# A change to a kernel

A Trainium2 kernel in raw Bass. Each change is traced through the code before it is run; then its result is given, and at the end why.

## The inputs

The reference program's inputs, by name, type and shape:

~~~text
x: float32 [6250, 128]
src: int32 [100000]
dst: int32 [100000]
edge_attr_32: float32 [100000, 32]
edge_weight: float32 [100000]
L0_gnn_W1: float32 [128, 128]
L0_gnn_b1: float32 [128]
L0_gnn_W2: float32 [128, 1]
L0_gnn_b2: float32 [1]
L0_gnn_W4: float32 [128, 128]
L0_gnn_b4: float32 [128]
L1_gnn_W0: float32 [128, 128]
L1_gnn_b0: float32 [128]
L1_gnn_W1: float32 [128, 128]
L1_gnn_b1: float32 [128]
L1_gnn_attention: float32 [2, 4, 32]
L1_gnn_scale: float32 [2, 4, 32]
L1_gnn_offset: float32 [2, 4, 32]
L2_gnn_Wq: float32 [128, 128]
L2_gnn_bq: float32 [128]
L2_gnn_Wk: float32 [128, 128]
L2_gnn_bk: float32 [128]
L2_gnn_Wv: float32 [128, 128]
L2_gnn_bv: float32 [128]
L2_gnn_We: float32 [32, 8]
L2_gnn_be: float32 [8]
L2_gnn_Wo: float32 [128, 128]
L2_gnn_bo: float32 [128]
L2_gnn_ln1_g: float32 [128]
L2_gnn_ln1_b: float32 [128]
L2_gnn_W1: float32 [128, 512]
L2_gnn_b1: float32 [512]
L2_gnn_W2: float32 [512, 128]
L2_gnn_b2: float32 [128]
L2_gnn_ln2_g: float32 [128]
L2_gnn_ln2_b: float32 [128]
L3_gnn_W1: float32 [128, 128]
L3_gnn_a_src1: float32 [4, 32]
L3_gnn_a_dst1: float32 [4, 32]
L3_gnn_b1: float32 [128]
L3_gnn_W2: float32 [128, 128]
L3_gnn_a_src2: float32 [4, 32]
L3_gnn_a_dst2: float32 [4, 32]
L3_gnn_b2: float32 [128]
~~~

## The kernel

This version passes the check below. Parts that the changes do not touch are left out, as marked.

~~~python
import concourse.bass as bass
from concourse import mybir
from contextlib import ExitStack
F32 = mybir.dt.float32
I32 = mybir.dt.int32
BF16 = mybir.dt.bfloat16
ALU = mybir.AluOpType
ACT = mybir.ActivationFunctionType
AX = mybir.AxisListType
N = 6250
E = 100000
D = 128
P = 128
CH = 784
EP = P * CH
B = 14
NG = CH // B
IT = NG // 2
NB = 49
# ... lines 20 to 29 left out
ROW = 132
ITEM = 138
# ... lines 32 to 38 left out
ZW = [ROW, ROW, ROW, 4, 4]
GMAX, SMAX = max(GW), max(SW)
# ... lines 41 to 44 left out
class Steps:
    def __init__(self, sem, start=0):
        self.sem, self.count = sem, start
    def add(self, by=1):
        self.count += by
    def value(self):
        return self.count
def build(nc, a, out):
    with ExitStack() as ctx:
        def sb(name, shape, dt=F32):
            return ctx.enter_context(nc.sbuf_tensor(name, shape, dt))
        def sem(name):
            return ctx.enter_context(nc.semaphore(name))
# ... lines 58 to 61 left out
        spread_wide = dram("spread_wide", [EP, ROW])
# ... lines 63 to 71 left out
        rows = sb("rows", [P, 2 * B * GMAX])
        dstf = sb("dstf", [P, 2, B, ROW])
# ... lines 74 to 79 left out
        cont = sb("cont", [P, CH])
# ... lines 81 to 120 left out
        zrow = sb("zrow", [P, ROW])
        chunkf = sb("chunkf", [P, 3])
        firstk = chunkf[:, 2:3]
        stage = rows[:, 0:KB * GMAX]
        nrows = [sums[:, k * KB * SMAX:(k + 1) * KB * SMAX] for k in range(NS)]
        o = KB * GMAX
        xT = rows[:, o:o + KB * P]
        t1 = rows[:, o + KB * P:o + 2 * KB * P].rearrange("p (b d) -> p b d", d=P)
        t2 = rows[:, o + 2 * KB * P:o + 3 * KB * P].rearrange("p (b d) -> p b d", d=P)
        o += 3 * KB * P
        zsts = [rows[:, o + k * KB * ROW:o + (k + 1) * KB * ROW] for k in range(ZS)]
        slim_at = 4 * KB * P
        x1s = [t2, rows[:, o:o + KB * P].rearrange("p (b d) -> p b d", d=P)]
        yq = rows[:, o + KB * P:o + 2 * KB * P].rearrange("p (b d) -> p b d", d=P)
        mixed = [t1, yq]
        dflat = dstf[:, :, :, :].rearrange("p s b d -> p (s b d)")
# ... lines 137 to 140 left out
        ntile = B * P
        LB = CH // 7
        def hot(tile, at, w):
            half = B * w // 2
            return tile[:, at:at + half].bitcast(BF16).rearrange("p (b w) -> p b w", b=B)
        def hot_turned(tile, at, w):
            half = B * w // 2
            return tile[:, at:at + half].bitcast(BF16).rearrange("p (w b) -> p w b", b=B)
# ... lines 149 to 154 left out
        hotS = hot_turned(ebuf, numbers_at + ntile // 2, P)
        hotSH = hot_turned(ebuf, 0, NB)
        mark = ebuf[:, numbers_at + ntile // 2:numbers_at + ntile // 2 + CH]
        ex = df
        o = numbers_at + ntile
# ... lines 160 to 175 left out
        zeros = sums[:, 0:B * ROW]
        dhotL = [hot_turned(rows, s * ntile // 2, P) for s in range(2)]
        dhotH = [hot_turned(rows, ntile + s * (B * NB // 2), NB) for s in range(2)]
        o = ntile + B * NB
        dlowb = rows[:, o:o + CH // 2].bitcast(BF16)
        dhighb = rows[:, o + CH // 2:o + CH].bitcast(BF16)
        o += CH
        dcnt = rows[:, o:o + NB]
        dincl = rows[:, o + 64:o + 64 + NB]
        begf = rows[:, o + 128:o + 128 + NB]
        dends = rows[:, o + 192:o + 192 + NB]
        dhas = rows[:, o + 256:o + 256 + NB]
        dscr = rows[:, o + 320:o + 320 + NB]
# ... lines 189 to 193 left out
        parts3f = [rows[:, o + k * D:o + (k + 1) * D].bitcast(BF16) for k in range(3)]
        rest3f = rows[:, o + 3 * D:o + 5 * D]
        outer = dflat[:, 512:512 + 2 * ITEM].rearrange("p (e k) -> p e k", k=ITEM)
        cslast = [outer[:, e, ITEM - 1:ITEM] for e in range(2)]
        hotL = [hot_turned(rows, s * ntile // 2, P) for s in range(2)]
        same = [hot(rows, ntile + s * ntile // 2, P) for s in range(2)]
        hotH = [hot_turned(rows, 2 * ntile + s * (B * NB // 2), NB) for s in range(2)]
        o = 2 * ntile + B * NB
        picked = rows[:, o:o + B * NB].rearrange("p (b w) -> p b w", w=NB)
        o += B * NB
        lows = [hot(msg, s * ntile // 2, P) for s in range(2)]
        hotT = [sums[:, s * ntile:(s + 1) * ntile].rearrange("p (b w) -> p b w", b=B) for s in range(2)]
        aflat = attr[:, :, :].rearrange("p s k -> p (s k)")
        endT = aflat[0:NB, 0:P]
        cell = aflat[:, 0:CH].rearrange("p (w b) -> p w b", b=16)
        payload = ebuf[:, 0:2 * B * ITEM].rearrange("p (s b k) -> p s b k", s=2, b=B)
        srows = [rows[:, k * (B + 1) * ITEM:(k + 1) * (B + 1) * ITEM].rearrange("p (b k) -> p b k", k=ITEM) for k in range(3)]
        attrT = rows[:, 3 * (B + 1) * ITEM:3 * (B + 1) * ITEM + 512]
        exqs = [rows[:, 6760 + k * 64:6760 + k * 64 + 4 * (B + 1)] for k in range(2)]
        ssums = [sums[:, 0:B * 136], sums[:, B * 136:2 * B * 136], dflat[:, 1792:1792 + B * 136]]
        psA = ctx.enter_context(nc.psum_tensor("psA", [P, 4096], F32))
        psMf = psA[:, 0:2048]
        psM = psMf.rearrange("p (a b) -> p a b", b=512)
        psT = psA[:, 2048:3072]
        psX = psA[:, 3072:4096]
        msgp = psA[:, 0:B * max(FW)]
        gated = psA[:, 2 * D:(B + 2) * D]
        exq = psA[:, B * max(FW):B * max(FW) + 8 * (B + 1)]
        chain_msg = psA[:, 0:(B + 1) * 132]
# ... lines 223 to 229 stand in the diff
        earlier = psA[:, seen_at + CH:seen_at + CH + P]
        nodep = psA[:, seen_at + CH + P:seen_at + CH + P + 1]
        lowg = psA[:, seen_at + CH + P + 1:seen_at + CH + P + 1 + 7 * B]
        RANKS = [(0, 10, 3072), (10, B, 3584)]
        cells = psA[:, 3968:3968 + NB]
        dcells = psM[:, 3, 0:NB]
        AR = 11
        msg_at = [j * ROW for j in range(AR)] + [1536 + j * ROW for j in range(B - AR)]
        w2p = psA[:, 2048 + B * D:2048 + B * D + D]
        mm256 = psMf[:, 0:KB * 256].rearrange("p (b d) -> p b d", d=256)
        mmX = psX[:, 0:KB * D].rearrange("p (b d) -> p b d", d=D)
        mmO = psMf[:, 0:KB * D].rearrange("p (b d) -> p b d", d=D)
        mmH = psMf[:, 0:KB * D].rearrange("p (b d) -> p b d", d=D)
        mmA = psMf[:, KB * D:KB * (D + 8)].rearrange("p (b d) -> p b d", d=8)
        loaded_first = sem("loaded_first")
        loaded = sem("loaded")
        dst_in = sem("dst_in")
        src_in = sem("src_in")
        ew_in = sem("ew_in")
        zeros_ready = sem("zeros_ready")
        dhist_ready = sem("dhist_ready")
        dhist_used = sem("dhist_used")
        dhist_done = sem("dhist_done")
        dbase_asked = sem("dbase_asked")
        dbase_sums = sem("dbase_sums")
        attr_ready = sem("attr_ready")
        sort_open = sem("sort_open")
        payload_ready = sem("payload_ready")
        held_copied = sem("held_copied")
        ones_ready = sem("ones_ready")
        keys_in = sem("keys_in")
        sorted_landed = [sem(f"sorted_landed{k}") for k in range(3)]
        sorted_used = sem("sorted_used")
# ... lines 263 to 268 stand in the diff
        zeroed = sem("zeroed")
        slim_zeroed = sem("slim_zeroed")
        zero_tile = sem("zero_tile")
        pool_const = sem("pool_const")
        consts = sem("consts")
        ends_ready = sem("ends_ready")
        endsT_ready = sem("endsT_ready")
        ends_copied = sem("ends_copied")
        ends_saved = sem("ends_saved")
        diag_ready = sem("diag_ready")
        diag_done = sem("diag_done")
        chains_ready = sem("chains_ready")
        first_ready = sem("first_ready")
        first_end = sem("first_end")
        index_ready = sem("index_ready")
        fix1_ready = sem("fix1_ready")
        keys_ready = sem("keys_ready")
        lowT_done = sem("lowT_done")
        lowT_copied = sem("lowT_copied")
        low_saved = sem("low_saved")
        hist_ready = sem("hist_ready")
# ... lines 290 to 301 left out
        hold_step = sem("hold_step")
# ... lines 303 to 315 left out
        dve_step = sem("dve_step")
# ... lines 317 to 319 left out
        dst_landed = [sem(f"dst_landed{s}") for s in range(2)]
        dst_used = sem("dst_used")
# ... lines 322 to 366 left out
        n_stage = sem("n_stage")
# ... lines 368 to 372 left out
        dtab_saved = sem("dtab_saved")
        scattered = [sem(f"scattered{k}") for k in range(ZS)]
        zfirst_in = sem("zfirst_in")
# ... lines 376 to 398 left out
        def _(sp):
            for q, by in ((rows_used, 2), (sums_saved[0], 16), (sums_saved[1], 16),
                          (dst_used, 2), (attr_turned, 2), (attr_copied, 1), (ebias_done, 1), (ebias_kept, 1),
# ... lines 402 to 457 left out
            def low_digits(g):
                sp.wait_ge(built, g + 1)
                sp.dma_start(lows[g % 2].rearrange("p b c -> p (b c)"),
                             low_all[:, g * ntile:(g + 1) * ntile].to_broadcast([P, ntile])).then_inc(low_landed[g % 2], 16)
# ... lines 462 to 475 left out
            for ph in range(6):
# ... lines 477 to 504 left out
                view = spread[ph].rearrange("(p c) d -> p c d", c=CH)
# ... lines 506 to 509 left out
                if ZW[ph] == 4:
                    sp.dma_start(dflat[:, 0:CH * 4], view.rearrange("p c d -> p (c d)")).then_inc(slim_in, 16)
                if ZW[ph] == ROW:
                    for g in range(NG):
                        sp.wait_ge(dst_used, g + 1 + ph * NG)
                        sp.dma_start(dstf[:, g % 2, :, :].rearrange("p b d -> p (b d)"),
                                     view[:, g * B:(g + 1) * B, :].rearrange("p b d -> p (b d)")).then_inc(dst_landed[g % 2], 16)
# ... lines 517 to 521 left out
                if ph == 1:
                    for s in range(2):
                        sp.wait_ge(sort_out[s], 16 * B * IT)
# ... lines 525 to 536 left out
        def _(pool):
# ... lines 538 to 557 left out
            def scatter_edges():
                for g in range(NG):
# ... lines 560 to 562 left out
                    for j in range(B):
                        pool.indirect_dma_start(by_src[:, :], bass.IndirectOffsetOnAxis(ap=place[:, s, j:j + 1], axis=0),
                                                payload[:, s, j, :], None).then_inc(sort_out[s], 16)
# ... lines 566 to 581 left out
            for ph in range(6):
# ... lines 583 to 601 left out
                pool.indirect_dma_start(zrow[:, 0:ZW[ph]], None, dst_table[ph][:, :],
                                        bass.IndirectOffsetOnAxis(ap=fixi[:, 0:1], axis=0)).then_inc(zfirst_in, 16)
# ... lines 604 to 616 left out
                else:
                    pool.wait_ge(tab_saved, 16 * KG * (TURN[ph] + 1))
                    for it in range(IT):
                        for s in range(2):
# ... lines 621 to 625 left out
                            for j in range(B):
                                at = (s * B + j) * GW[ph]
                                pool.indirect_dma_start(rows[:, at:at + GW[ph]], None, table[ph][:, :],
                                                        bass.IndirectOffsetOnAxis(ap=idx[:, s, j:j + 1], axis=0)).then_inc(rows_landed[s], 16)
                    for s in range(2):
                        pool.wait_ge(sums_saved[s], 16 + 16 * IT * (TURN[ph] + 1))
# ... lines 632 to 640 left out
        def _(pe):
# ... lines 642 to 647 left out
            pe.matmul(dcells, ident[:, :], zrow[:, 0:NB], start=True, stop=True)
            pe.matmul(cells, ident[:, :], zrow[:, 0:NB], start=True, stop=True)
# ... lines 650 to 655 left out
            pe.matmul(dcells, ident[:, :], zrow[:, 0:NB], start=False, stop=True, skip_group_check=True).then_inc(dhist_done, 1)
# ... lines 657 to 698 left out
            def rank_edges():
                pe.wait_ge(built, 3)
                prefixes(0)
                for g in range(NG):
                    s = g % 2
                    pe.wait_ge(cell_ready, g + 1)
                    for lo, hi, at in RANKS:
                        for j in range(lo, hi):
                            t = psA[:, at + (j - lo) * NB:at + (j - lo + 1) * NB]
# ... lines 708 to 713 left out
            x = Steps(n_x)
            xt = Steps(n_xT)
            gel = Steps(n_gelu)
            for ph in range(5):
                def turn_x(tile, ready, count):
# ... lines 719 to 721 left out
                    pe.wait_ge(n_xT, xt.value())
# ... lines 723 to 741 left out
                if ph == 3:
                    pe.wait_ge(bias3f_ready, 1)
                    project(0)
                    for k in range(KG):
                        turn_x(x1s[k % 2], x1_ready, k + 1)
                        for i in range(8):
                            if i >= 2:
                                gel.add()
                                pe.wait_ge(n_gelu, gel.value())
# ... lines 751 to 759 left out
                        pe.wait_ge(n_gelu, gel.value())
# ... lines 761 to 767 left out
                for g in range(KG if ph != 3 else 0):
# ... lines 769 to 777 left out
                    if ph:
                        x.add()
                        pe.wait_ge(n_x, x.value())
                    turn(KB, lambda b: t1[:, b, 0:D] if ph else X[:, g * KB + b, :]).then_inc(n_t, 1)
                    xt.add()
                    pe.wait_ge(n_xT, xt.value())
# ... lines 784 to 797 left out
                if ph == 1:
# ... lines 799 to 803 left out
                    for it in range(IT):
# ... lines 805 to 840 left out
        def _(act):
# ... lines 842 to 850 left out
            load_bias(load_first, "L0_gnn_b1")
            load_bias(load_first, "L0_gnn_b4")
            load_first(X[:, 0:NB - 1, :], a["x"][0:(NB - 1) * P, :].rearrange("(b p) d -> p b d", p=P))
            load_first(X[0:ROWS, NB - 1, :], a["x"][(NB - 1) * P:N, :])
            def save_first_tables(g):
                act.wait_ge(n_stage, g + 1)
                act.dma_start(table[0].rearrange("(b p) w -> p b w", p=P)[:, grp(g), :],
                              stage[:, 0:KB * GW[0]].rearrange("p (b w) -> p b w", b=KB)).then_inc(tab_saved, 16)
                act.dma_start(dst_table[0].rearrange("(b p) w -> p b w", p=P)[:, grp(g), :],
                              zslot(0, g)[:, 0:KB * ZW[0]].rearrange("p (b w) -> p b w", b=KB)).then_inc(dtab_saved, 16)
            act.wait_ge(endsT_ready, 1)
            act.activation(endT, psX[0:NB, 128:128 + P], ACT.Copy).then_inc(ends_copied, 1)
            def low_digits():
                act.wait_ge(lowT_done, 1)
                act.activation(lowT[:, 0:4, :].rearrange("r b c -> r (b c)"), psT[0:LB, 0:512], ACT.Copy)
                act.activation(lowT[:, 4:7, :].rearrange("r b c -> r (b c)"), psT[0:LB, 512:7 * P], ACT.Copy).then_inc(lowT_copied, 1)
            def source_ends():
                act.wait_ge(ends1_T, 1)
                act.wait_ge(ends_saved, 16)
                act.activation(endT, psT[0:NB, 0:P], ACT.Copy).then_inc(ends1_copied, 1)
            def payloads():
# ... lines 872 to 887 stand in the diff
                    act.wait_ge(scores_ready, NG + g + 1)
                    act.activation(exqs[g % 2], df[:, 0:n], ACT.Exp).then_inc(weights_ready, 1)
                def scale_tail(g):
                    act.wait_ge(weighed, g + 1)
                    for j in range(AR, B):
                        for h in range(4):
                            w = h * (B + 1) + j + 1
                            m = act.activation(psA[:, msg_at[j] + 33 * h:msg_at[j] + 33 * (h + 1)], srows[g % 3][:, j + 1, 33 * h:33 * (h + 1)],
                                               ACT.Copy, scale=exqs[g % 2][:, w:w + 1])
                    m.then_inc(tail_scaled, 1)
                exponentials(0)
                for g in range(NG):
                    scale_tail(g)
                    act.wait_ge(attr_turned, g + 3)
                    act.activation(attrT[:, 0:3 * P], psT[:, 0:3 * P], ACT.Copy)
                    act.activation(attrT[0:64, 3 * P:4 * P], psT[0:64, 3 * P:4 * P], ACT.Copy).then_inc(attr_copied, 1)
                    if g < NG - 1:
                        exponentials(g + 1)
                    act.wait_ge(sums_ready, NG + g + 1)
                    act.dma_start(states[1][0:EP, :].rearrange("(p c) w -> p c w", c=CH)[:, g * B:(g + 1) * B, :].rearrange("p b w -> p (b w)"),
                                  ssums[g % 3]).then_inc(pass_saved[g % 3], 16)
            low_digits()
            t = Steps(n_t)
            aq = Steps(n_act)
            ff = Steps(n_ff)
            for ph in range(6):
                def turned(how=ACT.Copy):
                    t.add()
                    act.wait_ge(n_t, t.value())
# ... lines 917 to 921 left out
                def call(o_ap, i_ap, f, **kw):
                    aq.add()
                    act.wait_ge(n_act, aq.value())
# ... lines 925 to 944 left out
                def evict(g):
                    act.wait_ge(n_mm, KG + g + 1)
                    z3 = zslot(1, g)[:, 0:KB * ROW].rearrange("p (b w) -> p b w", b=KB)
# ... lines 948 to 959 left out
                def features(g):
# ... lines 961 to 967 left out
                    if ph == 4:
# ... lines 969 to 972 left out
                        act.activation(aux[:, grp(g), 0:D], mm256[:, :, 0:D], ACT.Copy).then_inc(own_kept, 1)
# ... lines 974 to 981 left out
                    if ph in (1, 2):
                        act.activation(X[:, grp(g), :], t1[:, :, 0:D], ACT.Copy).then_inc(n_kept, 1)
                def keep(g):
                    turned()
                    act.activation(X[:, grp(g), :], yq, ACT.Copy).then_inc(n_kept, 1)
                if ph == 3:
                    turned()
                    inner(0)
                    for k in range(KG):
                        turned()
                        for i in range(8):
# ... lines 993 to 995 left out
                            act.wait_ge(n_ff, ff.value())
# ... lines 997 to 1030 left out
                else:
                    act.wait_ge(rows_used, 2 + TURN[ph] * NG)
                    for s in range(2):
                        act.activation(idx[:, s, :], src[:, s * B:(s + 1) * B], ACT.Copy).then_inc(idx_staged, 1)
                def chain_gates(g):
                    act.activation(chain_gate.rearrange("p (f b) -> p f b", b=B + 1)[:, :, 1:B + 1],
                                   cont[:, g * B:(g + 1) * B].unsqueeze(1).to_broadcast([P, F, B]), ACT.Copy).then_inc(gates_ready, 1)
# ... lines 1038 to 1041 left out
                for it in range(IT if ph != 1 else 0):
                    for s in range(2):
                        g = it * 2 + s
                        act.wait_ge(scores_ready, g + (1 + ph * NG))
                        if ph == 0:
                            act.activation(ex[:, s * B:(s + 1) * B], ex[:, s * B:(s + 1) * B], ACT.Exp, scale=-1.0, bias=b2b[:, 0:1]).then_inc(gate_ready, 1)
                            act.wait_ge(weights_ready, g + 1)
                            for j in range(B):
                                at = (s * B + j) * GW[0] + D
                                m = act.activation(gated[:, j * D:(j + 1) * D], rows[:, at:at + D], ACT.Copy, scale=wt[:, s, j:j + 1])
# ... lines 1052 to 1054 left out
                        else:
                            n = H * (B + 1)
                            act.activation((chain_exq if ph >= 3 else exq)[:, 0:n], df[:, 0:n], ACT.Exp).then_inc(weights_ready, 1)
                            act.wait_ge(sums_saved[s], it * 16 + (16 + 16 * IT * TURN[ph]))
                            mx3, sc3, nf3 = (t[:, 0:n].rearrange("p (h b) -> p h b", h=H) for t in (mx, sc, nf))
                            S3 = sums[:, s * B * W:(s + 1) * B * W].rearrange("p (b w) -> p b w", b=B)
                            m = act.activation(S3[:, :, F:F + H].rearrange("p b h -> p h b"), mx3[:, :, 1:B + 1], ACT.Copy)
                            if g < NG - 1:
                                act.activation(sc3[:, :, 0], mx3[:, :, B], ACT.Copy)
                                m = act.activation(nf3[:, :, 1:B + 1], cont[:, (g + 1) * B:(g + 2) * B].unsqueeze(1).to_broadcast([P, H, B]),
                                                   ACT.Copy, scale=BIG, bias=-BIG)
                            m.then_inc(next_ready, 1)
                        act.wait_ge(rows_used, g + (3 + TURN[ph] * NG))
                        act.activation(idx[:, s, :], src[:, bass.ds((g + 2) * B, B)], ACT.Copy).then_inc(idx_staged, 1)
                        act.wait_ge(sums_ready, g + (1 + ph * NG))
                        if ph >= 3:
                            act.activation(S3[:, :, 0:F], chain_msg.rearrange("p (f b) -> p b f", b=B + 1)[:, 1:B + 1, :], ACT.Copy).then_inc(states_turned, 1)
# ... lines 1072 to 1084 left out
                for k in range(H // 4):
                    m = act.activation(dflat[:, 2048 + k * 512:2048 + (k + 1) * 512], psM[:, 2 + k, :], ACT.Copy)
# ... lines 1087 to 1090 left out
        def _(dve):
            st = Steps(dve_step)
            def link(ins):
                ins.then_inc(dve_step, 1)
                st.add()
                dve.wait_ge(dve_step, st.value())
# ... lines 1097 to 1099 left out
            def tell(ins, steps):
                ins.then_inc(steps.sem, 1)
                steps.add()
                dve.wait_ge(steps.sem, steps.value())
# ... lines 1104 to 1109 left out
            def cp(o_, a_):
                return dve.tensor_scalar(o_, a_, 1.0, None, ALU.mult)
            def stt(o_, a_, s_, b_, op0, op1):
                return dve.scalar_tensor_tensor(o_, a_, s_, b_, op0, op1)
            def red(o_, a_, op=ALU.add):
                return dve.tensor_reduce(o_, a_, AX.X, op)
            link(dve.memset(zrow[:, :], 0.0))
# ... lines 1117 to 1127 left out
            link(dve.tensor_copy(numbers, colf[:, :].unsqueeze(2).to_broadcast([P, P, B])))
# ... lines 1129 to 1132 left out
            link(stt(dlowb, highf, float(-P), dstF, ALU.mult, ALU.add))
            link(dve.tensor_copy(dhighb, highf))
            for g in range(NG):
                s, ce = g % 2, slice(g * B, (g + 1) * B)
                dve.wait_ge(dhist_used, g + 1)
                tt(dhotL[s], dlowb[:, ce].unsqueeze(1).to_broadcast([P, P, B]), numbers, ALU.is_equal)
                tt(dhotH[s], dhighb[:, ce].unsqueeze(1).to_broadcast([P, NB, B]), numbers[:, 0:NB, :], ALU.is_equal).then_inc(dhist_ready, 1)
# ... lines 1140 to 1153 left out
            link(stt(dscr, dends, float(-1 - EP), dhas, ALU.add, ALU.mult))
            link(ts(nidx[:, 0, 0:NB], dscr, float(EP), ALU.add))
            dve.wait_ge(ends_copied, 1)
            def source_digits():
# ... lines 1158 to 1161 left out
                link(stt(lowf, highf, float(-P), keyf, ALU.mult, ALU.add))
# ... lines 1163 to 1165 left out
            def first_edges():
# ... lines 1167 to 1171 left out
                link(tt(cont[:, 1:CH], dstF[:, 1:CH], dstF[:, 0:CH - 1], ALU.is_equal))
                dve.wait_ge(diag_done, 1)
                chain_masks(0, dstF[:, 0:1], dstF[:, CH - 1:CH])
            def chain_masks(k, first, last):
                link(stt(chains[k][:, :], psX[:, 0:P], last, tmpm, ALU.is_equal, ALU.mult))
                link(stt(fars[k][:, :], psX[:, P:2 * P], first, tmp2, ALU.is_equal, ALU.mult))
# ... lines 1178 to 1183 left out
            def mark_sources(g):
                ce = slice(g * B, (g + 1) * B)
                tt(hotS, lowb[:, ce].unsqueeze(1).to_broadcast([P, P, B]), numbers, ALU.is_equal)
                tt(hotSH, highb[:, ce].unsqueeze(1).to_broadcast([P, NB, B]), numbers[:, 0:NB, :], ALU.is_equal).then_inc(hist_ready, 1)
            def split_two(first, parts, rest, tile):
# ... lines 1189 to 1195 left out
                link(stt(tile, parts[1], ident[:, 1:2], tile, ALU.mult, ALU.add))
                return stt(tile, parts[2], ident[:, 2:3], tile, ALU.mult, ALU.add)
# ... lines 1198 to 1205 left out
                dve.wait_ge(bias3f_ready, 1)
            def halve_scales():
                for k in range(2):
                    one = bias[:, bb(f"scale{k}"), :]
                    link(ts(one, one, 0.5, ALU.mult))
                both = bias[:, bb("offset1"), :]
                link(tt(both, both, bias[:, bb("offset0"), :], ALU.add))
                link(ts(both, both, 0.5, ALU.mult))
            def source_bases():
                dve.wait_ge(hist_used, NG)
                dve.tensor_copy(cnt, cells).then_inc(base_asked, 1)
                dve.wait_ge(base_asked, 1)
                dve.wait_ge(base_sums, 1)
                link(dve.tensor_tensor_scan(incl, ones[:, 0:NB], psX[:, 320:320 + NB], 0.0, ALU.mult, ALU.add))
                link(tt(incl, incl, psX[:, 320:320 + NB], ALU.subtract))
                link(tt(base, incl, psX[:, 256:256 + NB], ALU.add))
                dve.tensor_tensor(endf, base, cnt, ALU.add).then_inc(ends1_ready, 1)
                dve.wait_ge(ends1_ready, 1)
                link(ts(has, cnt, 0.0, ALU.is_gt))
                link(stt(scr, endf, float(-1 - EP), has, ALU.add, ALU.mult))
# ... lines 1226 to 1246 stand in the diff
                    note(cp(lowg, lowb[:, g * B:(g + 7) * B]))
                tt(hotL[s], lowb[:, ce].unsqueeze(1).to_broadcast([P, P, B]), numbers, ALU.is_equal)
                tt(hotH[s], highb[:, ce].unsqueeze(1).to_broadcast([P, NB, B]), numbers[:, 0:NB, :], ALU.is_equal)
                dve.wait_ge(low_landed[s], 16 * (g // 2 + 1))
                tt(hotT[s], lows[s], nodep.unsqueeze(2).to_broadcast([P, B, P]), ALU.is_equal)
                dve.wait_ge(dve_step, st.value())
# ... lines 1253 to 1259 stand in the diff
                dve.tensor_tensor_scan(aflat[:, 0:CH], mark, seenf, 0.0, ALU.mult, ALU.add).then_inc(cell_ready, 1)
# ... lines 1261 to 1290 stand in the diff
                dve.tensor_copy(nodep, nodef[:, 0:1]).then_inc(sort_open, 1)
                dve.wait_ge(sort_open, 1)
# ... lines 1293 to 1306 stand in the diff
                        fold_first_norm()
            source_digits()
            for g in range(M0):
                s, ce = g % 2, slice(g * B, (g + 1) * B)
                if g >= 2:
                    dve.wait_ge(hist_used, g - 1)
                tt(dhotL[s], lowb[:, ce].unsqueeze(1).to_broadcast([P, P, B]), numbers, ALU.is_equal)
                tt(dhotH[s], highb[:, ce].unsqueeze(1).to_broadcast([P, NB, B]), numbers[:, 0:NB, :], ALU.is_equal).then_inc(hist_ready, 1)
            dve.wait_ge(hist_used, M0)
            dve.wait_ge(loaded_first, 16 * FIRST_LOADS)
            aq = Steps(n_act)
            ad = Steps(n_actd)
            x = Steps(n_x)
            mm = Steps(n_mm)
            ff2 = Steps(n_ff2)
            fr = Steps(ff2_read)
            heads_told = Steps(head_ready)
            pr = Steps(proj_read)
            stg = Steps(n_stage)
            usd = Steps(nrow_used)
            opn = Steps(n_open)
# ... lines 1328 to 1330 left out
            tn = Steps(n_t)
            kp = Steps(n_kept)
            def bcol(name):
                return bias[:, bb(name), :].unsqueeze(1).to_broadcast([P, KB, D])
# ... lines 1335 to 1338 left out
            def ask(ins):
# ... lines 1340 to 1342 left out
                dve.wait_ge(n_actd, ad.value())
# ... lines 1344 to 1357 left out
            def take_spread():
                ad.add()
                dve.wait_ge(n_actd, ad.value())
                link(dve.reciprocal(small[:, 10, 0:KB], small[:, 1, 0:KB]))
                stt(small[:, 9, 0:KB], spreadv[:, :, 0], -1.0, small[:, 10, 0:KB], ALU.mult, ALU.mult).then_inc(n_norm, 1)
            def norm(t, tmp, h, o_, last=None):
# ... lines 1364 to 1367 left out
                link(tt(h4(t, h), h4(t, h), sm(0, h).unsqueeze(3).to_broadcast(full), ALU.subtract))
# ... lines 1369 to 1371 left out
                m = tt(h4(o_, h), h4(t, h), sm(1, h).unsqueeze(3).to_broadcast(full), ALU.mult)
# ... lines 1373 to 1376 left out
            def sorted_pass():
                H, d1, F, W = 4, 33, ROW, 136
                n = H * (B + 1)
                e3 = ebuf[:, :].rearrange("p (h c) -> p h c", c=CH)
                fs = Steps(front_step)
                accs = Steps(acc_step, (B - 1) * NG)
# ... lines 1383 to 1387 left out
                def fronted():
                    dve.wait_ge(front_step, fs.value())
# ... lines 1390 to 1397 left out
                def chain_costs(g):
                    fronted()
                    front(ts(hb(nf)[:, :, 1:B + 1], cg[:, g % 2, :].unsqueeze(1).to_broadcast([P, H, B]), -1.0, ALU.add, BIG, ALU.mult))
                def carry_max(g):
                    front(cp(hb(sc)[:, :, 0], hb(mx)[:, :, B]))
                def scores(g):
                    front(cp(hb(sc)[:, :, 1:B + 1], srows[g % 3][:, 1:B + 1, ROW:ROW + 4].rearrange("p b h -> p h b")))
# ... lines 1405 to 1413 left out
                def keep_max(g):
# ... lines 1415 to 1417 left out
                    front(cp(S3[:, :, F:F + H].rearrange("p b h -> p h b"), hb(mx)[:, :, 1:B + 1]))
                def weigh(g):
                    e3x = hb(exqs[g % 2])[:, :, 1:B + 1]
                    dve.wait_ge(weights_ready, NG + g + 1)
                    tt(e3x, e3x, srows[g % 3][:, 1:B + 1, ITEM - 2].unsqueeze(1).to_broadcast([P, H, B]), ALU.mult).then_inc(weighed, 1)
                def messages(g):
# ... lines 1424 to 1428 left out
                    tt(msgp[:, 0:AR * F].rearrange("p (b h d) -> p b h d", b=AR, h=H), h4(srows[g % 3][:, 1:AR + 1, 0:F], H),
                       eq[:, :, 1:AR + 1].rearrange("p h b -> p b h").unsqueeze(3).to_broadcast([P, AR, H, d1]), ALU.mult).then_inc(sorted_used, 1)
                    front(tt(fixr[:, 0:F].rearrange("p (h d) -> p h d", h=H), Sp[:, 0:F].rearrange("p (h d) -> p h d", h=H),
                             eq[:, :, 0].unsqueeze(2).to_broadcast([P, H, d1]), ALU.mult))
                    dve.wait_ge(sorted_used, g + 1)
                    fronted()
                def add_row(g, j):
                    S3 = ssums[g % 3].rearrange("p (b w) -> p b w", w=W)
                    if j:
                        dve.wait_ge(acc_step, accs.value())
# ... lines 1439 to 1441 left out
                    m = stt(S3[:, j, 0:F], prev, cg[:, g % 2, j:j + 1], psA[:, msg_at[j]:msg_at[j] + F], ALU.mult, ALU.add)
# ... lines 1443 to 1447 left out
                def edge_bias(g):
                    dve.wait_ge(ebias_done, g + 2)
                    tt(e3[:, :, g * B:(g + 1) * B], psX[:, 0:8 * B].rearrange("p (b h) -> p h b", h=8),
                       beb[:, :].unsqueeze(2).to_broadcast([P, 8, B]), ALU.add).then_inc(ebias_kept, 1)
# ... lines 1452 to 1509 left out
            for ph in range(6):
                if ph < 5:
                    st4 = stage[:, 0:KB * GW[ph]].rearrange("p (b w) -> p b w", b=KB)
                    if ph == 0:
                        for z in zsts:
                            link(dve.memset(z.rearrange("p (b w) -> p b w", w=ROW)[:, :, D:ROW], 0.0))
                    elif ph == 2:
                        link(dve.memset(h4(st4[:, :, D:GW[2]], 8)[:, :, :, 16:17], 1.0))
                    elif ph > 2:
# ... lines 1519 to 1521 left out
                def head(g):
# ... lines 1523 to 1527 left out
                    tell(tt(h4(f1, 8), Rh[:, :, :, 0:16], sm(2, 8).unsqueeze(3).to_broadcast([P, KB, 8, 16]), ALU.mult), heads_told)
                    tell(dve.memset(small[:, 11, 0:1], 0.0), usd)
                def inner(g):
                    x1 = x1s[g % 2]
                    mm.add()
                    dve.wait_ge(n_mm, mm.value())
                    tell(tt(x1, mmO, X[:, grp(g), :], ALU.add), pr)
                    spread_of(x1)
                def outer_first(g):
                    dve.wait_ge(x1_ready, g + 1)
                    dve.wait_ge(n_kept, kp.value())
                    link(tt(yq, x1s[g % 2], bcol("L2_gnn_ln1_g"), ALU.mult))
                    ff2.add()
                    dve.wait_ge(n_ff2, ff2.value())
# ... lines 1542 to 1558 left out
                def features(g, first=False):
                    Xg = X[:, grp(g), :]
                    Ag = aux[:, grp(g), 0:D]
                    if not first and ph < 5:
                        dve.wait_ge(n_t, tn.value())
                    if ph in (1, 2) and not first or ph in (2, 4) and first:
                        dve.wait_ge(n_kept, kp.value())
# ... lines 1566 to 1575 left out
                    if ph == 2:
# ... lines 1577 to 1579 left out
                        tell(tt(h4(f1, 4), Rh[:, :, :, 0:32], sm(2, 4).unsqueeze(3).to_broadcast([P, KB, 4, 32]), ALU.mult), usd)
# ... lines 1581 to 1585 left out
                    if ph in (4, 5):
# ... lines 1587 to 1596 left out
                        link(tt(pair, pair, small[:, 6, 0:28].unsqueeze(1).to_broadcast([P, 2, 28]), ALU.mult))
                        if ph == 5 and g >= 2:
                            dve.wait_ge(n_stage, KG * 5 + g - 1)
                        tell(tt(h4(mix, 4), Rh[:, :, :, 0:32], e1.unsqueeze(3).to_broadcast([P, KB, 4, 32]), ALU.mult), usd)
                        if ph == 5 and g:
                            take_spread()
                        link(tt(h4(f2, 4), h4(Ag, 4), e2.unsqueeze(3).to_broadcast([P, KB, 4, 32]), ALU.mult))
# ... lines 1604 to 1610 left out
                        if ph == 5:
                            link(stt(mix, mix, 0.0, Xg, ALU.max, ALU.add))
                            ask_spread(mix)
                def tables(g):
                    Ag = aux[:, grp(g), 0:D]
                    mm.add()
                    dve.wait_ge(n_evict, g + 1) if ph == 1 else dve.wait_ge(n_mm, mm.value())
# ... lines 1618 to 1628 left out
                    if ph == 0:
                        link(cp(st4[:, :, 0:D], m1))
                        link(cp(st4[:, :, D:2 * D], X[:, grp(g), :]))
# ... lines 1632 to 1634 left out
                        link(tt(Ag, Ag, indeg[:, grp(g)].unsqueeze(2).to_broadcast([P, KB, D]), ALU.mult))
                        link(tt(Ag, Ag, X[:, grp(g), :], ALU.add))
                    if ph == 1:
                        link(tt(f2, z3[:, :, 0:D], bcol("att"), ALU.mult))
                        link(red(sm(2, 4), h4(f2, 4)))
                        tell(stt(z3[:, :, D:ROW], sm(2, 4), 0.2, sm(2, 4), ALU.mult, ALU.max), stg)
# ... lines 1641 to 1648 left out
                    if ph in (3, 4):
                        link(cp(h4(st4[:, :, 0:132], 4)[:, :, :, 0:32], h4(m1, 4)))
                        if ph == 3:
                            link(cp(Ag, m1))
                        link(cp(st4[:, :, 132:136], scores[:, :, 0:4]))
                        spread_free()
                        link(cp(z3, scores[:, :, 4:8]))
                        link(tt(sm(2, 4), st4[:, :, 132:136], z3, ALU.add))
                        tell(stt(aux[:, grp(g), D:D + 4], sm(2, 4), 0.2, sm(2, 4), ALU.mult, ALU.max), stg)
# ... lines 1658 to 1692 left out
                if ph == 0:
                    first_edges()
                    dve.memset(cont[:, 0:1], 0.0).then_inc(chains_ready, 1)
# ... lines 1696 to 1712 left out
                    return ap[:, 0:n].rearrange("p (h b) -> p h b", h=H)
                if ZW[ph] == 4:
                    dve.wait_ge(slim_in, 16 * (ph - 2))
                    dve.wait_ge(zfirst_in, 16 * (ph + 1))
                    z = dflat[:, 0:CH * 4].rearrange("p (c h) -> p c h", h=4)
                    link(cp(z[:, 0, :], zrow[:, 0:4]))
                    for h in range(4):
                        link(dve.tensor_tensor_scan(ebuf[:, h * CH:(h + 1) * CH], cont[:, :], z[:, :, h], 0.0, ALU.mult, ALU.add))
                e3 = ebuf[:, :].rearrange("p (h c) -> p h c", c=CH)
                if ph != 1:
                    for s in range(2):
                        dve.wait_ge(sums_saved[s], 16 + 16 * IT * TURN[ph])
                    link(dve.memset(sums[:, (2 * B - 1) * W:2 * B * W], 0.0))
                    if ph >= 3:
                        dve.wait_ge(n_kept, kp.value())
                        link(dve.memset(chain_gate.rearrange("p (f b) -> p f b", b=B + 1)[:, :, 0], 0.0))
                    link(dve.memset(held[:, B - 1, :], 0.0)) if ZW[ph] == ROW else None
                    link(cp(w2p, bias[:, bb("L0_gnn_W2"), :])) if ph == 0 else None
                    link(dve.memset(mx[:, :], 0.0))
                du = Steps(dst_used, 2 + NG * ph)
# ... lines 1733 to 1739 stand in the diff
                part, A = (msgp, F) if ph else (gated, D)
                def same_chain(g):
                    return cont[:, g * B:(g + 1) * B]
                def hold(g, j, first=False):
                    s = g % 2
                    prev = held[:, j - 1, :] if j else held[:, B - 1, :]
                    if j:
                        dve.wait_ge(hold_step, holds.value())
                    if first and j == 0:
                        m = cp(held[:, 0, :], zrow[:, 0:D])
                    else:
                        m = stt(held[:, j, :], prev, same_chain(g)[:, j:j + 1], dstf[:, s, j, 0:D], ALU.mult, ALU.add)
                    if j < B - 1:
                        m.then_inc(hold_step, 1)
                        holds.add()
                    else:
                        m.then_inc(dst_used, 1)
                        du.add()
                def turned_messages(g, G3, Sp):
                    eq = hb(chain_exq)
                    by_feature = chain_msg.rearrange("p (h d b) -> p h d b", h=H, b=B + 1)
# ... lines 1761 to 1763 left out
                    note(tt(by_feature[:, :, :, 0], Sp[:, 0:F].rearrange("p (h d) -> p h d", h=H), eq[:, :, 0].unsqueeze(2).to_broadcast([P, H, d1]), ALU.mult))
                    dve.wait_ge(gates_ready, g + 1 + (ph - 3) * NG)
                    tell(tt(by_feature[:, :, :, 1:B + 1].rearrange("p h d b -> p b h d"), h4(G3[:, :, 0:F], H),
                            eq[:, :, 1:B + 1].rearrange("p h b -> p b h").unsqueeze(3).to_broadcast([P, B, H, d1]), ALU.mult), ru)
                    dve.wait_ge(dve_step, st.value())
                    tell(dve.tensor_tensor_scan(chain_msg, chain_gate, chain_msg, 0.0, ALU.mult, ALU.add), su)
                def turn(it, last):
                    for s in range(2):
                        g = it * 2 + s
                        ahead = not (last and s)
                        G3 = rows[:, s * B * GW[ph]:(s + 1) * B * GW[ph]].rearrange("p (b w) -> p b w", b=B)
# ... lines 1775 to 1777 left out
                        dve.wait_ge(rows_landed[s], it * (16 * B) + (16 * B + TURN[ph] * IT * 16 * B))
                        if ph == 0:
                            G1 = G3[:, :, 0:D]
                            link(tt(G1, held, G1, ALU.subtract))
                            link(stt(G1, G1, 0.0, w2p.unsqueeze(1).to_broadcast([P, B, D]), ALU.max, ALU.mult))
# ... lines 1783 to 1790 left out
                        else:
                            s3 = hb(sc)[:, :, 1:B + 1]
                            if ph == 2:
                                link(tt(G3[:, :, 0:D], G3[:, :, 0:D], held, ALU.mult))
                                link(red(s3.rearrange("p h b -> p b h"), h4(G3[:, :, 0:D], 8)))
                                link(stt(s3, s3, 0.25, e3[:, :, ce], ALU.mult, ALU.add))
                            if ph >= 3:
                                link(tt(s3, G3[:, :, 132:136].rearrange("p b h -> p h b"), e3[:, 0:4, ce], ALU.add))
                                link(stt(s3, s3, 0.2, s3, ALU.mult, ALU.max))
# ... lines 1800 to 1807 left out
                            dve.wait_ge(sums_saved[s], it * 16 + (16 + 16 * IT * TURN[ph]))
                            dve.wait_ge(weights_ready, g + (1 + NG * ph))
                            e3x = hb(exq)[:, :, 1:B + 1]
                            note(tt(fixr[:, 0:F].rearrange("p (h d) -> p h d", h=H), Sp[:, 0:F].rearrange("p (h d) -> p h d", h=H),
                                    hb(exq)[:, :, 0].unsqueeze(2).to_broadcast([P, H, d1]), ALU.mult))
                            tell(tt(msgp[:, 0:B * F].rearrange("p (b h d) -> p b h d", b=B, h=H), h4(G3[:, :, V:V + F], H),
                                    e3x.rearrange("p h b -> p b h").unsqueeze(3).to_broadcast([P, B, H, d1]), ALU.mult), ru)
                            dve.wait_ge(dve_step, st.value())
                        if wide and ahead:
                            nxt = (it + s) * 16 + (16 + 16 * IT * ph)
                            dve.wait_ge(dst_landed[1 - s], nxt)
                        for j in range(B):
                            if ph == 0 and j in [0] + [k + 1 for k in MSG_PARTS[:-1]]:
                                if j <= MSG_PARTS[-2]:
                                    parts.add()
                                    dve.wait_ge(msg_ready, parts.value())
                                else:
                                    dve.wait_ge(rows_used, g + 3)
                            if j:
                                dve.wait_ge(acc_step, accs.value())
# ... lines 1828 to 1830 left out
                            m = stt(S3[:, j, 0:A], prev, same_chain(g)[:, j:j + 1], part[:, j * A:(j + 1) * A], ALU.mult, ALU.add)
# ... lines 1832 to 1841 left out
                        dve.wait_ge(sums_ready, su.value())
                        if wide and ahead:
                            dve.wait_ge(dst_used, du.value())
                wr = Steps(weights_ready)
                if ph != 1:
                    if ph:
                        link(cp(hb(sc)[:, :, 0], hb(mx)[:, :, B]))
                        link(ts(hb(nf)[:, :, 1:B + 1], same_chain(0).unsqueeze(1).to_broadcast([P, H, B]), -1.0, ALU.add, BIG, ALU.mult))
                    if wide:
                        dve.wait_ge(dst_landed[0], 16 + 16 * IT * ph)
                        dve.wait_ge(zfirst_in, 16 * (ph + 1))
                        for j in range(B):
                            hold(0, j, first=True)
                        dve.wait_ge(dst_used, du.value())
                    for it in range(IT):
                        turn(it, it == IT - 1)
# ... lines 1858 to 1877 left out
                dve.tensor_tensor(dg, ident[:, :].unsqueeze(1).to_broadcast(three), last[:, F:F + H].unsqueeze(2).to_broadcast(three),
                                  ALU.mult).then_inc(st_diag, 1)
                dve.wait_ge(st_max, ph)
                link(tt(vv, psMf[:, 0:H * P].rearrange("p (h c) -> p h c", h=H), fars[int(ph == 1)][:, :].unsqueeze(1).to_broadcast(three), ALU.add))
                link(red(fixk[:, 0:H], vv, ALU.max))
                dve.tensor_tensor(vv, vv, fixk[:, 0:H].unsqueeze(2).to_broadcast(three), ALU.subtract).then_inc(st_diff, 1)
# ... lines 1884 to 1891 left out
                link(tt(hd(msg[:, 0:F]), hd(psX[:, 0:F]), fixm[:, 3, 0:H].unsqueeze(2).to_broadcast([P, H, d1]), ALU.mult))
                link(tt(hd(fixr[:, 0:F]), hd(fixr[:, 0:F]), fixm[:, 2, 0:H].unsqueeze(2).to_broadcast([P, H, d1]), ALU.mult))
# ... lines 1894 to 1927 left out
~~~

## The check

Each version is built for the chip and then run in the instruction-level simulator with its race detector on. The run must end, and the outputs must be finite and agree with the reference within bounds. A version can fail by a data race, a semaphore race, a deadlock, NaN or inf, wrong values, a read of memory that it has not written, or a refusal by the build. The simulator fills memory that was never written with NaN and refuses most reads of bytes that still belong to an earlier tile. The race detector takes semaphore waits and drains, with what follows from them, as order. Queue order serves between TensorE's matmuls and transposes, except in the row-tile case below; on another engine it does not order a compute instruction's write after an earlier compute instruction's read, whatever the distance. It also counts as data races, when nothing orders them, two engines on one PSUM bank and 32-partition quadrant, reads included; two matmuls from different row tiles of one tiling mode into one bank and quadrant; and two Pool instructions in which different Q7 cores both read or both write the same 16 partitions, the cores being counted from each operand's start partition. A wait on an engine's compute instruction covers its earlier compute instructions. Most reads of SBUF or PSUM bytes last written under another tensor's name are refused, padding included.

## Change 1, to the kernel above

~~~diff
--- before.py
+++ after.py
@@ -223,7 +223,8 @@
         chain_gate = rows[:, 5120:5120 + (B + 1) * 132]
         chain_exq = psA[:, 2048:2048 + 4 * (B + 1)]
         held = psA[:, 2048:2048 + B * D].rearrange("p (b d) -> p b d", d=D)
-        heldS = psA[:, 0:B * ROW].rearrange("p (b d) -> p b d", d=ROW)
+        sort_held = psA[:, 0:(B + 1) * ROW]
+        sort_gate = rows[:, 2 * ntile + 2 * B * NB:2 * ntile + 2 * B * NB + 66 * (B + 1)]
         seen_at = 2048
         seenf = psA[:, seen_at:seen_at + CH]
         seen = seenf.rearrange("p (w b) -> p w b", b=16)
@@ -263,6 +264,8 @@
         pass_saved = [sem(f"pass_saved{k}") for k in range(3)]
         front_step = sem("front_step")
         gates_ready = sem("gates_ready")
+        turned1 = sem("turned1")
+        carried1 = sem("carried1")
         states_turned = sem("states_turned")
         weighed = sem("weighed")
         tail_scaled = sem("tail_scaled")
@@ -872,16 +875,33 @@
                 act.wait_ge(ones_ready, 1)
                 act.wait_ge(ew_in, 48)
                 act.wait_ge(src_in, 48)
+                view = sort_held.rearrange("p (f b) -> p f b", b=B + 1)
+                def turn_held(g):
+                    act.wait_ge(dst_landed[g % 2], 16 + 16 * IT + 16 * (g // 2))
+                    if g:
+                        act.activation(view[:, :, 0], view[:, :, B], ACT.Copy).then_inc(carried1, 1)
+                        act.wait_ge(carried1, g)
+                        act.wait_ge(held_copied, g)
+                        act.activation(view[:, :, 1:B + 1].rearrange("p f b -> p b f"), dstf[:, g % 2, :, :], ACT.Copy)
+                    else:
+                        act.wait_ge(zfirst_in, 32)
+                        act.activation(view[:, :, 0:2], zrow[:, :].unsqueeze(2).to_broadcast([P, ROW, 2]), ACT.Copy)
+                        act.activation(view[:, :, 2:B + 1].rearrange("p f b -> p b f"), dstf[:, 0, 1:B, :], ACT.Copy)
+                    act.activation(sort_gate.rearrange("p (f b) -> p f b", b=B + 1)[:, :, 1:B + 1],
+                                   cont[:, g * B:(g + 1) * B].unsqueeze(1).to_broadcast([P, 66, B]), ACT.Copy).then_inc(turned1, 1)
+                turn_held(0)
                 for g in range(NG):
                     s, ce = g % 2, slice(g * B, (g + 1) * B)
                     act.wait_ge(dst_used, 2 + NG + g + 1)
                     if g >= 2:
                         act.wait_ge(sort_out[s], 16 * B * (g // 2))
                     act.activation(payload[:, s, :, 0:ROW].rearrange("p b (h d) -> p b h d", d=33)[:, :, :, 0:32],
-                                   heldS[:, :, 0:D].rearrange("p b (h d) -> p b h d", d=32), ACT.Copy)
-                    act.activation(payload[:, s, :, ROW:ROW + 4], heldS[:, :, D:ROW], ACT.Copy).then_inc(held_copied, 1)
+                                   view[:, 0:D, 1:B + 1].rearrange("p (h d) b -> p b h d", d=32), ACT.Copy)
+                    act.activation(payload[:, s, :, ROW:ROW + 4], view[:, D:ROW, 1:B + 1].rearrange("p f b -> p b f"), ACT.Copy).then_inc(held_copied, 1)
                     act.activation(payload[:, s, :, ITEM - 2], ew[:, ce], ACT.Copy)
                     act.activation(payload[:, s, :, ITEM - 1], src[:, ce], ACT.Copy).then_inc(payload_ready, 1)
+                    if g < NG - 1:
+                        turn_held(g + 1)
             def sorted_pass():
                 n = 4 * (B + 1)
                 def exponentials(g):
@@ -1226,21 +1246,12 @@
                 link(ts(nidx[:, 2, 0:NB], scr, float(EP), ALU.add))
                 link(dve.memset(mark, 1.0))
                 link(dve.memset(mark.rearrange("p (w b) -> p w b", b=16)[:, :, 0:1], 0.0))
-            def hold_row(holds, g, j):
-                if j:
-                    dve.wait_ge(hold_step, holds.value())
-                elif g:
-                    dve.wait_ge(held_copied, g)
-                    dve.wait_ge(dst_landed[g % 2], 16 + 16 * IT + 16 * (g // 2))
-                if g == 0 and j == 0:
-                    m = cp(heldS[:, 0, :], zrow[:, :])
-                else:
-                    m = stt(heldS[:, j, :], heldS[:, (j - 1) % B, :], cont[:, g * B + j:g * B + j + 1], dstf[:, g % 2, j, :], ALU.mult, ALU.add)
-                if j < B - 1:
-                    m.then_inc(hold_step, 1)
-                    holds.add()
-                else:
-                    m.then_inc(dst_used, 1)
+            def hold_turn(g):
+                half = 66 * (B + 1)
+                dve.wait_ge(turned1, g + 1)
+                dve.tensor_tensor_scan(sort_held[:, 0:half], sort_gate, sort_held[:, 0:half], 0.0, ALU.mult, ALU.add)
+                dve.tensor_tensor_scan(sort_held[:, half:2 * half], sort_gate, sort_held[:, half:2 * half],
+                                       0.0, ALU.mult, ALU.add).then_inc(dst_used, 1)
             def build(g):
                 s, ce = g % 2, slice(g * B, (g + 1) * B)
                 if g % 7 == 0:
@@ -1253,7 +1264,7 @@
                 link(tt(same[s], lows[s], lowg[:, g % 7 * B:(g % 7 + 1) * B].unsqueeze(2).to_broadcast([P, B, P]), ALU.is_equal))
                 tt(same[s], same[s], earlier.unsqueeze(1).to_broadcast([P, B, P]), ALU.mult).then_inc(built, 1)
                 dve.wait_ge(built, g + 3)
-            def place_edges(holds, g):
+            def place_edges(g):
                 s = g % 2
                 dve.wait_ge(prefix_done, g + 1)
                 link(cp(seen[:, :, 0], cell[:, :, B]))
@@ -1261,30 +1272,21 @@
                 dve.wait_ge(cell_ready, g + 1)
                 if g < NG - 1:
                     build(g + 1)
-                held_next = g < NG - 1
                 dve.wait_ge(ranks_done, g + 1)
                 for k, (lo, hi, at) in enumerate(RANKS):
                     m = tt(picked[:, lo:hi, :], psA[:, at:at + (hi - lo) * NB].rearrange("p (b w) -> p b w", w=NB),
                            hotH[s][:, :, lo:hi].rearrange("p w b -> p b w"), ALU.mult)
-                    if k == 0 and held_next:
-                        hold_row(holds, g + 1, 0)
                 note(m)
-                if held_next:
-                    hold_row(holds, g + 1, 1)
                 dve.wait_ge(dve_step, st.value())
                 note(red(spot[:, :], picked))
-                if held_next:
-                    hold_row(holds, g + 1, 2)
                 dve.wait_ge(dve_step, st.value())
                 if g >= 2:
                     dve.wait_ge(sort_out[s], 16 * B * (g // 2))
                 cp(place[:, s, :], spot[:, :]).then_inc(place_ready, 1)
-                if held_next:
-                    for j in range(3, B):
-                        hold_row(holds, g + 1, j)
+                if g < NG - 1:
+                    hold_turn(g + 1)
                 dve.wait_ge(place_ready, g + 1)
             def sort_edges():
-                holds = Steps(hold_step, (B - 1) * NG)
                 dve.memset(payload[:, :, :, 0:ROW].rearrange("p s b (h d) -> p (s b) h d", d=33)[:, :, :, 32:33], 1.0).then_inc(ones_ready, 1)
                 link(dve.memset(seenf, 0.0))
                 link(cp(earlier, tmpm))
@@ -1293,14 +1295,12 @@
                 dve.wait_ge(ones_ready, 1)
                 dve.wait_ge(ends1_saved, 16)
                 link(ts(cell[:, :, B], base, 1.0, ALU.mult))
+                link(dve.memset(sort_gate.rearrange("p (f b) -> p f b", b=B + 1)[:, :, 0], 0.0))
                 build(0)
-                dve.wait_ge(zfirst_in, 32)
-                dve.wait_ge(dst_landed[0], 16 + 16 * IT)
-                for j in range(B):
-                    hold_row(holds, 0, j)
+                hold_turn(0)
                 dve.wait_ge(dst_used, 2 + NG + 1)
                 for g in range(NG):
-                    place_edges(holds, g)
+                    place_edges(g)
                     dve.wait_ge(dst_used, 2 + NG + min(g + 2, NG))
                     if g == 2:
                         fold_weights()
@@ -1733,7 +1733,7 @@
                 su = Steps(sums_ready, NG * ph)
                 ru = Steps(rows_used, 2 + NG * TURN.get(ph, 0))
                 sr = Steps(scores_ready, NG * ph)
-                holds = Steps(hold_step, (B - 1) * NG * ph)
+                holds = Steps(hold_step, (B - 1) * NG * (ph - int(ph > 1)))
                 accs = Steps(acc_step, (B - 1) * NG * ph)
                 parts = Steps(msg_ready)
                 wide = int(ZW[ph] == ROW)
~~~

### Trace

1. The diff, in order.
   - `heldS` (psA 0..1848) becomes `sort_held` (psA 0..1980). `sort_gate` is new in `rows`: 990 columns.
   - The semaphores `turned1` and `carried1` are new.
   - ACT gains `turn_held(g)`, and its payload copies read `view`.
   - DVE `hold_row` becomes `hold_turn`: two scans, with `dst_used` on the second.
   - `place_edges` loses the interleaved rows and calls `hold_turn(g + 1)` after `place`.
   - `sort_edges` gains a memset of column 0 of `sort_gate` before `build(0)`, and loses DVE's waits on `zfirst_in` 32 and `dst_landed[0]`.
   - The phase-level start of `hold_step` changes.

2. Sizes. `(B+1)*ROW` = 15*132 = 1980, so `sort_held` lies in banks 0 to 3 and ends below `seen_at` = 2048. With ntile = 1792 and B*NB = 686, `sort_gate` starts at 3584+1372 = 4956 and ends at 5946. `hotH` fills 3584..4270 and `picked` 4270..4956, so the gate begins where `picked` ends. `rows` must hold `chain_gate` up to 7100, so it fits.

3. Values. At g=0 `view[:, :, 0:2]` is zrow and columns 2..14 are `dstf` rows 1..13. Column 0 has gate 0 and gives zrow. Column 1 has gate cont[0], set by `dve.memset(cont[:, 0:1], 0.0)`, so it gives zrow, as the old row 0 did. Column j+1 gives cont_j * previous + dstf_j. At g=1 column 0 receives column 14 of g=0 through `carried1`, and gate 0 restarts the scan with that value. Each half is 66 features * 15 = 990, a whole number of features. The values match the old recurrence.

4. Operands. Each scan takes its data from PSUM and its gate from SBUF, so only one tensor input is in PSUM, as the Trainium skill requires of VectorE. All PSUM writes are fp32. Legal.

5. ACT against itself. Does the write of columns 1..14 follow ACT's own reads? `turn_held(g)` waits `held_copied` >= g, and iterations 0..g-1 have made g increments. The read of column B in the carry is closed by `act.wait_ge(carried1, g)`. At g=1 and g=55 both counts are exact.

6. ACT against DVE. The scan for g waits `turned1` >= g+1, and its increment sits on the last activation of `turn_held(g)`, which covers the earlier ones. ACT reads and rewrites only after `dst_used` >= 2+NG+g+1, which follows both scans. While ACT fills banks 0 to 3, DVE works at 2048 and above in PSUM. No bank overlap there.

7. `dst_used` and the loads. SP loads g of phase 1 after `dst_used` >= g+57, which is hold g-2 complete. That hold followed `turned1`, hence ACT's read of the `dstf` slot. For g=2 that is 59 = 2+56+1. The waits `16 + 16*IT + 16*(g//2)` give 464 for g=0 and g=1, and 896 for g=54 and g=55. One load per slot is outstanding, so these counts are unambiguous.

8. Deadlock? DVE in place g waits for `turned1` g+2. ACT needs payload g first, hence `sort_out` of g-2, whose place was signalled before. `place_ready` g also comes before `hold_turn(g + 1)`. No cycle.

9. `hold_step`. Phase 0 makes 13*56 = 728 increments and the sort now makes none. Phase 2 starts at 728*(2-1) = 728. Consistent.

10. First writes of `sort_held`. ACT waits `ones_ready`, which covers DVE's earlier PSUM reads of the tables, then `dst_landed[0]` and `zfirst_in`. The read of zrow is carried on by `turned1`, through DVE, to later phases.

11. Who used rows 4956..5946 before? NB = 49 and the 1024-column `psX` that holds `mmX` suggest KB = 7. The phase 2 row `D` plus 8*17 gives 264, and GW[0] is 256, so GMAX is taken as 264. Then xT starts at 1848, t2 ends at 4536, `zsts[0]` is 4536..5460 and `zsts[1]` is 5460..6384. The gate lies over both.

12. Those slots hold phase 1 features: `evict(g)` fills `zslot(1, g)`, DVE writes `z3[:, :, D:ROW]` and tells `n_stage`, then DMAs read the slot to save or scatter it (`scattered[k]` per slot). The Trainium skill says only the full count means the transfer is done. DVE's `n_stage` precedes those reads and orders nothing after them.

13. ACT's gate write is behind `dst_landed[0]`. That load takes the spread the slots were scattered into, so it comes after the scatters' reads; ACT's wait on `zfirst_in`, whose gather reads `dst_table[1]`, comes after the saves' reads. This closes for ACT.

14. Does the DVE memset of gate column 0 have the same protection? It stands after `ones_ready`, `sort_open` and `ends1_saved` 16, and before `build(0)`. None of these names a slot read. The old waits on `zfirst_in` and `dst_landed[0]` stood after `build(0)`, whose row writes end at 3927, below `zsts[0]`; `picked`, which enters slot 0, came after them. Now the writes at 4956+15f fall in both slots, and the first wait that covers the DMA reads is `turned1` in `hold_turn(0)`, after the memset. Phase 3 sets its gate column only after `slim_in` and `zfirst_in`; this memset has no such wait in front of it.

15. The waits of lines 1696 to 1712, the issue of the `ends1` save and the body of `zslot` are left out. A wait there on the saves and the scatters would close step 14. The place of `parts3f`, if `fold_weights` uses it during the sort, is also not shown.

16. End of the sort. `srows` loads over the gate follow `sort_out`, which follows payload 55, `dst_used` and the last scan. Closed.

17. Weighing. Counts, values and handshakes close. One access stays open: DVE's column memset over `zsts[0]` and `zsts[1]` while phase 1 slot DMAs may still read them, with no printed order. The forecast is a data race in SBUF on that memset, tempered by the waits not shown.

Verdict before the run: it fails with a data race (chance of passing: 42 in 100).

### Result

The version failed with a data race.

~~~text
RaceCondition: Single-core race (core 0)
WRITE(rows) without proper synchronization with prior op READ(rows) that updates dtab_saved to 224, but this WRITE only waited on dtab_saved >= 208. The prior op is SDMA packets on HWDGE queue of SP (qSPDynamicHW) engines 0,1,2,3,4,5,6,7,8,9,10,11,12,13,14,15 (#178 on engine 0).
Prior Instruction I-316 :  SP DMACopy wait:S[n_stage]>=14 out=[dt.float32@dst_table1_set+709632:[[132, 128], [16896, 7], [1, 132]]] in=[dt.float32@rows_set+4536:[[7392, 128], [132, 7], [1, 132]]] queue=qSPDynamicHW mode=Copy oob_is_err=True cce_op=AluOpType.bypass single_packet=False ant_dge_precooked=True  update:S[dtab_saved]+=16
Current Instruction I-33393 : DVE Memset wait:S[dve_step]>=418 out=[dt.float32@rows_set+4956:[[7392, 128], [15, 66]]] mode=Const constant=0  update:S[dve_step]++1
~~~

## Trying a fix

Step 14 found it: the DVE memset writes from `rows` 4956, inside slot 0 (4536 to 5460), while SP's `dst_table1` save may still read it. The save brings `dtab_saved` to 224; the memset is ordered only after 208. Waits on `zfirst_in` and `dst_landed[0]` must precede it.

~~~diff
--- before.py
+++ after.py
@@ -1296,6 +1296,8 @@
                 dve.wait_ge(ends1_saved, 16)
                 link(ts(cell[:, :, B], base, 1.0, ALU.mult))
+                build(0)
+                dve.wait_ge(zfirst_in, 32)
+                dve.wait_ge(dst_landed[0], 16 + 16 * IT)
                 link(dve.memset(sort_gate.rearrange("p (f b) -> p f b", b=B + 1)[:, :, 0], 0.0))
-                build(0)
                 hold_turn(0)
                 dve.wait_ge(dst_used, 2 + NG + 1)
~~~

The `zfirst_in` gather reads `dst_table[1]`, so it likely follows all its saves; `dst_landed[0]` at 464 likely follows the scatters from both slots. Both counts stood here before the change, and neither needs a later DVE step, so no deadlock is expected. ACT fills columns 1 to 14 while the memset fills column 0, so they share no bytes. The main risk is hidden: `fold_weights` may use `parts3f` inside the gate, since its offset is left out. Chance of passing: 77 in 100.

The patched version passed the check.

The run confirms that the waits now ahead of the memset order it, and that no fault in the gate's range shows at `fold_weights`; the patched version was not run on a chip. It cures the fault and keeps the scans. "must precede it" is unproven for `zfirst_in`. The patch also moves `build(0)` ahead of the memset, with its wait on `low_landed[0]`. That wait is for another SP DMA, which may itself cover the save's read if it is issued later on the same rings; so the run does not show which wait closes the race. `hold_turn(0)` gets both added waits through `turned1` anyway. What each wait carries was guessed from left-out lines.

## Why change 1 failed

The rule comes from the race detector's message: a write to SBUF must be ordered after every earlier DMA that reads those bytes. The full count of that DMA's semaphore gives this order; so does the full count of a later DMA on the same rings, since within one ring a later packet's write comes after an earlier packet's read. Before the change, DVE's waits on `zfirst_in` and `dst_landed[0]` stood ahead of its first write into the slots, that of `picked`.

A chip has the same hole. An overwrite before the read would put zeros in `dst_table1`. The save waits only for `n_stage` 14 and is probably issued well before the memset, so actual corruption seems unlikely; this was not run on a chip.

The trace in hindsight. Step 14 decided it, on the slot range from steps 11 and 12. The message confirms the inferred sizes: a row of 7392 = 2*14*264 columns, and a slot 0 at 4536 of 924 columns. It settles step 15's first doubt: no left-out wait covers the last save. Step 14's claim that `turned1` is the first wait that covers the DMA reads is unproven: `build(0)` waits on `low_landed[0]` before it, and an SP load issued after the save on the same rings would cover that save's read. Steps 11 to 13 rested on inferred KB and GMAX and on the unprinted body of `zslot`; step 13's order through the spread also needs left-out lines, though the pass of the patched version agrees with it. The message names slot 0 only, and a save, not a scatter. For slot 1 no race is shown.

To carry over. When a change places a new buffer over a region that earlier DMAs read, check every writer of it, initialising memsets included, for an order after all of those DMAs' reads; removing waits from one engine can leave that engine's new write uncovered though the other engine still waits.
